# A change to a kernel

A Trainium2 kernel in Tile. Each change is traced through the code before it is run; then its result is given, and at the end why.

## The kernel

This version passes the check below.

~~~python
from contextlib import ExitStack
import concourse.bass as bass
import concourse.tile as tile
from concourse import mybir
from concourse.masks import make_identity
from concourse._compat import with_exitstack
F32 = mybir.dt.float32
F16 = mybir.dt.float16
BF16 = mybir.dt.bfloat16
I32 = mybir.dt.int32
F8 = mybir.dt.float8e4
AF = mybir.ActivationFunctionType
ALU = mybir.AluOpType
AX = mybir.AxisListType
PSUM = bass.MemoryType.PSUM
DRAM = bass.MemoryType.DRAM
P = 128
HEADS = 16
NK = 13
NS = NK // 2
QN = 30
KN = QN + NK - 1
QR = 32
KV = 3 * KN
GROUP = 4
GT = GROUP * P
MAXB = 18
PSB = 6
RING = 8 * P
QB = 32
Q_MAX = 7.5
Q_EPS = 1e-30
LN_EPS = 1e-5
F8_SCALE = 64.0
BELOW_ONE = 1.0 - 2.0 ** -24
MASKED = -1e38
XS = 4.0
PS = 1024.0
QO, KO, VO, PO, FO = 0, 512, 1024, 1536, 2048
@with_exitstack
def macaron_kernel(
    ctx: ExitStack,
    tc: tile.TileContext,
    x: bass.AP,
    qkv_w: bass.AP,
    qkv_b: bass.AP,
    rpb: bass.AP,
    proj_w: bass.AP,
    proj_b: bass.AP,
    ffn_w: bass.AP,
    ffn_b: bass.AP,
    out: bass.AP,
):
    nc = tc.nc
    n_batch, length, dim = x.shape
    xf = x.rearrange("b l c -> (b l) c")
    of = out.rearrange("b l c -> (b l) c")
    KC = dim // P
    D = dim // HEADS
    NB = dim // QB
    NREL = 2 * NK - 1
    NT = n_batch * length // P
    NG = length // GT
    QSCALE = D ** -0.5
    assert D == QB == 32 and KC == 4 and rpb.shape == (HEADS, NREL) and length % GT == 0
    const = ctx.enter_context(tc.tile_pool(name="const", bufs=1))
    dram = ctx.enter_context(tc.tile_pool(name="dram", bufs=2, space=DRAM))
    ps_m = ctx.enter_context(tc.tile_pool(name="ps_m", bufs=3, space=PSUM))
    ps_s = ctx.enter_context(tc.tile_pool(name="ps_s", bufs=1, space=PSUM))
    ps_v = ctx.enter_context(tc.tile_pool(name="ps_v", bufs=1, space=PSUM))
    xp = ctx.enter_context(tc.tile_pool(name="xp", bufs=20))
    yp = ctx.enter_context(tc.tile_pool(name="yp", bufs=1))
    sm = ctx.enter_context(tc.tile_pool(name="sm", bufs=2))
    q8p = ctx.enter_context(tc.tile_pool(name="q8p", bufs=1))
    hlp = ctx.enter_context(tc.tile_pool(name="hlp", bufs=1))
    xtp = ctx.enter_context(tc.tile_pool(name="xtp", bufs=3))
    x2p = ctx.enter_context(tc.tile_pool(name="x2p", bufs=2))
    vtp = ctx.enter_context(tc.tile_pool(name="vtp", bufs=2))
    ident = const.tile([P, P], F32, name="ident")
    make_identity(nc, ident)
    nudge = const.tile([P, 1], F32, name="nudge")
    nc.gpsimd.memset(nudge, -(2.0 ** -28) * (1 + 2.0 ** -10))
    least = const.tile([P, 2 * NB], F32, name="least")
    nc.vector.memset(least, F8_SCALE * XS * Q_EPS)
    p_scale = const.tile([P, MAXB], F32, name="p_scale")
    nc.vector.memset(p_scale, PS)
    minus_half = const.tile([P, 2], F32, name="minus_half")
    nc.gpsimd.memset(minus_half, -0.5)
    wt = const.tile([P, 2, KC, 5 * dim], F16, name="wt")
    half_ffn_b = const.tile([P, dim], F32, name="half_ffn_b")
    after_b = const.tile([P, dim], F32, name="after_b")
    qk_b = const.tile([P, 2, KC], F32, name="qk_b")
    coef = const.tile([P, 4], F32, name="coef")
    cf, cp, alpha = coef[:, 0:1], coef[:, 1:2], coef[:, 2:3]
    table = const.tile([P, 3, KC, KN], F32, name="table")
    halo = const.tile([P, KC, 2, 2, KN], F16, name="halo")
    def bc(t, n):
        return t.unsqueeze(2).to_broadcast([t.shape[0], t.shape[1], n])
    def blocks(t):
        return t.rearrange("p (n q) -> p n q", q=QB)
    def tie_to_lower(t):
        nc.vector.scalar_tensor_tensor(t, t, BELOW_ONE, t, ALU.mult, ALU.min)
        ti = t.bitcast(I32)
        nc.vector.tensor_scalar(ti, ti, 1, None, ALU.bitwise_or)
    def product(pm, lhs, rhs):
        n = 0
        for a, b in ((0, 1), (1, 0), (0, 0)):
            for c in range(KC):
                nc.tensor.matmul(
                    pm, lhs(a, c), rhs(b, c), start=(n == 0), stop=(n == 3 * KC - 1)
                )
                n += 1
    slots = {}
    def begin(slot, stage, rank=5):
        slots.setdefault(slot, []).append((rank, stage))
    def run_slot(slot):
        for _, stage in sorted(slots.pop(slot, ()), key=lambda e: e[0]):
            for n, rank in stage:
                begin(slot + n, stage, rank)
                break
    xs, ys = {}, {}
    def load(t):
        xs[t] = xp.tile([P, dim], F32, tag="x", name=f"x{t}")
        nc.sync.dma_start(out=xs[t], in_=xf[t * P : (t + 1) * P, :])
    def statistics(t, which, mv):
        st = sm.tile([P, 6], F32, tag=f"st{which}", name=f"st{which}_{t}")
        nc.vector.bn_stats(st, xs[t])
        nc.vector.bn_aggr(mv, st)
    def factors(t, which, mv, n=1):
        rs = sm.tile([P, n], F32, tag=f"rs{which}{n}", name=f"rs{which}_{t}")
        nc.gpsimd.tensor_scalar(
            rs, mv[:, :n, 1], XS ** -2, LN_EPS * XS ** -2, ALU.mult, ALU.add
        )
        nc.gpsimd.tensor_tensor(rs, rs, minus_half[:, :n], ALU.pow)
        nb = sm.tile([P, n], F32, tag=f"nb{which}{n}", name=f"nb{which}_{t}")
        if n == 1:
            nc.gpsimd.tensor_scalar(nb, mv[:, 0, 0:1], rs, -1.0, ALU.mult, ALU.mult)
        else:
            nc.gpsimd.tensor_tensor(nb, mv[:, :n, 0], rs, ALU.mult)
            nc.gpsimd.tensor_scalar(nb, nb, -1.0, None, ALU.mult)
        return rs, nb
    def high(y, hl):
        nc.scalar.copy(hl[:, :, 0, :], y)
    def low(y, hl, dst):
        nc.vector.tensor_tensor(hl[:, :, 1, :], y, hl[:, :, 0, :], ALU.subtract)
        nc.sync.dma_start_transpose(out=dst, in_=hl.rearrange("p u s k -> p (u s k)"))
    together = {}
    def enlist(slot, t, which):
        together.setdefault(slot, ([], []))[0].append((t, which))
    def moments(slot, t, which):
        tiles, mv = together[slot]
        if not mv:
            mv.append(sm.tile([P, 2, 2], F32, tag="mv", name=f"mv{slot}"))
        statistics(t, which, mv[0][:, tiles.index((t, which)), :])
    def quantised_norms(slot):
        tiles, mv = together.pop(slot)
        n = len(tiles)
        rs, nb = factors(slot, "q", mv[0], n)
        yield 1, 1
        y = yp.tile([P, 2, dim], F32, tag="yq", bufs=2, name=f"yq{slot}")[:, :n]
        for u, (t, _) in enumerate(tiles):
            nc.scalar.activation(
                y[:, u], xs[t], AF.Identity, bias=nb[:, u : u + 1], scale=rs[:, u : u + 1]
            )
        yield 1, 1
        yb = y.rearrange("p u (n q) -> p (u n) q", q=QB)
        sc = sm.tile([P, 2 * NB], F32, tag="sc", name=f"sc{slot}")[:, : n * NB]
        nc.vector.tensor_reduce(sc, yb, AX.X, ALU.max, apply_absolute_value=True)
        nc.vector.scalar_tensor_tensor(
            sc, sc, F8_SCALE / Q_MAX, least[:, : n * NB], ALU.mult, ALU.max
        )
        r = sm.tile([P, 2 * NB], F32, tag="r", name=f"r{slot}")[:, : n * NB]
        nc.vector.reciprocal(r, sc)
        yield 1, 1
        nc.gpsimd.tensor_tensor(yb, yb, bc(r, QB), ALU.mult)
        yield 1, 1
        q8 = q8p.tile([P, 2, dim], F8, tag="q8", name=f"q8_{slot}")[:, :n]
        nc.scalar.activation(q8, y, AF.Identity, bias=nudge, saturate=False)
        yield 1, 3
        nc.gpsimd.tensor_tensor(
            yb, q8.rearrange("p u (n q) -> p (u n) q", q=QB), bc(sc, QB), ALU.mult
        )
        yield 1, 3
        hl = hlp.tile([P, 2, 2, dim], F16, tag="hlq", name=f"hlq{slot}")[:, :n]
        high(y, hl)
        yield 1, 1
        xT = xtp.tile([P, 2, 2, KC, P], F16, tag="xT", name=f"xT{slot}")
        low(y, hl, xT[:, :n].rearrange("p u s c q -> p (u s c) q"))
        for u, (t, _) in enumerate(tiles):
            ys[t] = xT[:, u]
    def ffn(t, which):
        xT = ys.pop(t)
        pm = ps_m.tile([P, dim], F32, tag="mm", name=f"pm{which}_{t}")
        product(
            pm, lambda s, c: xT[:, s, c, :], lambda s, c: wt[:, s, c, FO : FO + dim]
        )
        yield 1, 8
        nc.vector.scalar_tensor_tensor(xs[t], pm, cf, xs[t], ALU.mult, ALU.add)
    def first_half(t):
        yield from ffn(t, "f1")
        mv = sm.tile([P, 1, 2], F32, tag="mvn2", name=f"mvn2_{t}")
        statistics(t, "n2", mv[:, 0, :])
        yield 2, 2
        rs, nb = factors(t, "n2", mv)
        yield 1, 2
        y = yp.tile([P, 1, dim], F32, tag="yn2", bufs=1, name=f"yn2_{t}")
        nc.scalar.activation(y[:, 0], xs[t], AF.Identity, bias=nb, scale=rs)
        hl = hlp.tile([P, 1, 2, dim], F16, tag="hln2", name=f"hln2_{t}")
        high(y, hl)
        yield 1, 2
        g, i = divmod(t, GROUP)
        if i == 0:
            x2[g] = x2p.tile([P, 2, KC, GROUP, P], F16, tag="x2", name=f"x2_{g}")
        low(y, hl, x2[g][:, :, :, i, :].rearrange("p s c q -> p (s c) q"))
    x2 = {}
    v_dram = {}
    def values(t):
        g, i = divmod(t, GROUP)
        b, in_batch = divmod(t * P, length)
        if in_batch == 0:
            v_dram[b] = dram.tile([2, length, dim], F16, tag="vd", name=f"vd{b}")
        xg = x2[g]
        pm = ps_m.tile([P, dim], F32, tag="mm", name=f"pmv_{t}")
        product(pm, lambda s, c: xg[:, s, c, i, :], lambda s, c: wt[:, s, c, VO : VO + dim])
        yield 1, 7
        vt = vtp.tile([P, 2, dim], F16, tag="vt", name=f"vt{t}")
        nc.scalar.copy(vt[:, 0, :], pm)
        nc.vector.tensor_tensor(vt[:, 1, :], pm, vt[:, 0, :], ALU.subtract)
        nc.sync.dma_start(
            out=v_dram[b][:, in_batch : in_batch + P, :].rearrange("s l c -> l s c"), in_=vt
        )
    n_blocks = -(-length // QN)
    def span(j):
        q0 = min(j * QN, length - QN)
        return q0, min(max(q0 - NS, 0), length - KN)
    def kind(j):
        return 1 if j == 0 else 2 if j == n_blocks - 1 else 0
    def late(j):
        return QR - QN if j == n_blocks - 1 else 0
    group_blocks = []
    done = 0
    for g in range(NG):
        first = done
        while done < n_blocks and span(done)[1] + KN <= (g + 1) * GT:
            done += 1
        assert done - first <= MAXB
        group_blocks.append((first, done))
    assert done == n_blocks
    n_items = n_batch * NG * KC
    qk, probs, stacks = {}, {}, {}
    def item_of(m):
        g, c = divmod(m, KC)
        return g // NG, g % NG, c
    def project_qk(m):
        b, g, c = item_of(m)
        xg = x2[b * NG + g]
        t = qkp.tile([P, 2, 2, KN + GT], F16, tag="qk", name=f"qk{m}")
        qk[m] = t
        pms = []
        def project(s):
            pm = ps_m.tile([P, GT], F32, tag="mm", name=f"pmqk{s}_{m}")
            pms.append(pm)
            o = (QO, KO)[s] + c * P
            product(
                pm,
                lambda a, kc: wt[:, a, kc, o : o + P],
                lambda a, kc: xg[:, a, kc].rearrange("p i q -> p (i q)"),
            )
        def put_high(s):
            bias = qk_b[:, s, c : c + 1]
            nc.scalar.activation(t[:, s, 0, KN:], pms[s], AF.Identity, bias=bias)
        def put_low(s):
            bias = qk_b[:, s, c : c + 1]
            nc.vector.scalar_tensor_tensor(
                t[:, s, 1, KN:], pms[s], bias, t[:, s, 0, KN:], ALU.add, ALU.subtract
            )
        project(0)
        yield 1, 5
        project(1)
        put_high(0)
        if g > 0:
            nc.scalar.copy(t[:, :, :, :KN], halo[:, c])
        yield 1, 6
        put_low(0)
        put_high(1)
        if c == KC - 1:
            del x2[b * NG + g]
        yield 1, 0
        put_low(1)
        yield 2, 8
        if g + 1 < NG:
            nc.scalar.copy(halo[:, c], t[:, :, :, GT:])
    def load_stack(b, g, pair):
        j0, j1 = group_blocks[g]
        st = vsp.tile([P, MAXB, 2 * P], F16, tag="vs", name=f"vs{b}_{g}_{pair}")
        stacks[b, g, pair] = st
        vd = v_dram[b]
        runs = []
        for j in range(j0, j1):
            k0 = span(j)[1]
            if runs and k0 == runs[-1][1] + runs[-1][2] * QN:
                runs[-1][2] += 1
            else:
                runs.append([j - j0, k0, 1])
        for r, s in enumerate((0, 0, 1)):
            for i, k0, n in runs:
                nc.sync.dma_start(
                    out=st[r * KN : (r + 1) * KN, i : i + n, :],
                    in_=bass.AP(
                        vd.tensor, vd.offset + (s * length + k0) * dim + pair * 2 * P,
                        [[dim, KN], [QN * dim, n], [1, 2 * P]],
                    ),
                )
    def softmax(m):
        b, g, c = item_of(m)
        j0, j1 = group_blocks[g]
        n = j1 - j0
        t = qk.pop(m)
        ps = ps_s.tile([P, 3, 2, 256], F32, tag="s", name=f"ps{m}")
        for i in range(n):
            q0, k0 = (KN + at - g * GT for at in span(j0 + i))
            q0 -= late(j0 + i)
            u, w = divmod(i, PSB)
            for part, sides in ((0, 2), (1, 1)):
                for h in range(4):
                    rows = slice(h * D, (h + 1) * D)
                    nc.tensor.matmul(
                        ps[rows, u, :sides, w * KN : (w + 1) * KN],
                        t[rows, 0, part, q0 : q0 + QR], t[rows, 1, :sides, k0 : k0 + KN],
                        start=part == 0, stop=part == 1,
                    )
        def pieces(i, e):
            while i < e:
                u, w = divmod(i, PSB)
                whole = max((e - i) // PSB, 1) if w == 0 else 1
                f = min(e, (u + whole) * PSB)
                yield slice(u, u + whole), slice(w, w + (f - i) // whole)
                i = f
        yield 1, 9
        sf = sfp.tile([P, MAXB, KN], F32, tag="sf", name=f"sf{m}")
        s4 = sf.rearrange("p (u w) k -> p u w k", w=PSB)
        p4 = ps[:, :, :, : PSB * KN].rearrange("p u a (w k) -> p a u w k", k=KN)
        first = 1 if kind(j0) == 1 else 0
        last = n - (1 if kind(j1 - 1) == 2 else 0)
        for i, e in ((0, first), (first, last), (last, n)):
            for u, w in pieces(i, e):
                o = s4[:, u, w, :]
                bias = table[:, kind(j0 + i), c, :].unsqueeze(1).unsqueeze(1).to_broadcast(o.shape)
                nc.vector.tensor_tensor(o, p4[:, 0, u, w, :], bias, ALU.add)
        for u, w in pieces(0, n):
            o = s4[:, u, w, :]
            nc.vector.tensor_tensor(o, o, p4[:, 1, u, w, :], ALU.add)
        yield 5, 2
        s = sf[:, :n, :]
        top = sm.tile([P, MAXB], F32, tag="top", name=f"top{m}")
        nc.vector.tensor_reduce(top[:, :n], s, AX.X, ALU.max)
        yield 1, 4
        nc.gpsimd.tensor_tensor(s, s, bc(top[:, :n], KN), ALU.subtract)
        yield 1, 9
        nc.scalar.activation(s, s, AF.Exp, scale=alpha)
        yield 1, 4
        total = sm.tile([P, MAXB], F32, tag="total", name=f"total{m}")
        nc.vector.tensor_reduce(total[:, :n], s, AX.X, ALU.add)
        nc.vector.reciprocal(total[:, :n], total[:, :n])
        nc.vector.tensor_tensor(total[:, :n], total[:, :n], p_scale[:, :n], ALU.mult)
        yield 1, 4
        nc.gpsimd.tensor_tensor(s, s, bc(total[:, :n], KN), ALU.mult)
        yield 2, 8
        p = p_tile
        ph = p[:, :n, :KN]
        nc.scalar.copy(ph, s)
        nc.scalar.copy(p[:, :n, 2 * KN : KV], ph)
        yield 1, 4
        nc.gpsimd.tensor_tensor(p[:, :n, KN : 2 * KN], s, ph, ALU.subtract)
        pT = ptp.tile([P, MAXB, P], F16, tag="pT", name=f"pT{m}")
        nc.sync.dma_start_transpose(out=pT[:, :n, :], in_=p[:, :n, :].rearrange("p n k -> p (n k)"))
        probs[m] = pT
    def attend(m):
        b, g, c = item_of(m)
        j0, j1 = group_blocks[g]
        n = j1 - j0
        pT = probs.pop(m)
        st = stacks[b, g, c // 2]
        col = (c % 2) * P
        per = n if n * QN <= 512 else -(-n // 2)
        pv = ps_v.tile([P, 2, 512], F32, tag="v", name=f"pv{m}")
        for i in range(n):
            u, w = divmod(i, per)
            r = late(j0 + i)
            for h in range(4):
                nc.tensor.matmul(
                    pv[h * D : (h + 1) * D, u, w * QN : (w + 1) * QN],
                    st[:KV, i, col + h * D : col + (h + 1) * D],
                    pT[:KV, i, h * QR + r : h * QR + r + QN],
                    start=True, stop=True,
                )
        runs = []
        for i in range(n):
            u, w = divmod(i, per)
            q0 = b * length + (j0 + i) * QN
            skip = b * length + span(j0 + i)[0]
            skip = q0 - skip
            at, q, e = w * QN + skip, q0, QN - skip
            while e:
                k = min(e, (q // RING + 1) * RING - q)
                r = runs[-1] if runs else None
                if r and r[0] == u and r[1] + r[3] == at and q % RING:
                    r[3] += k
                else:
                    runs.append([u, at, q, k])
                at, q, e = at + k, q + k, e - k
        if c % 2 == 1:
            del stacks[b, g, c // 2]
        yield 1, 0
        for u, at, q, k in runs:
            r = q % RING
            nc.scalar.activation(
                ring[:, 0, c, r : r + k], pv[:, u, at : at + k], AF.Copy, scale=1.0 / PS
            )
        yield 1, 0
        for u, at, q, k in runs:
            r = q % RING
            nc.vector.scalar_tensor_tensor(
                ring[:, 1, c, r : r + k], pv[:, u, at : at + k], 1.0 / PS, ring[:, 0, c, r : r + k],
                ALU.mult, ALU.subtract,
            )
    def project_out(t, slot):
        r = t * P % RING
        pm = ps_m.tile([P, dim], F32, tag="mm", name=f"pmo_{t}")
        product(
            pm, lambda s, c: ring[:, s, c, r : r + P], lambda s, c: wt[:, s, c, PO : PO + dim]
        )
        yield 1, 8
        nc.vector.scalar_tensor_tensor(xs[t], pm, cp, xs[t], ALU.mult, ALU.add)
        moments(slot, t, "n3")
    def second_half(t):
        yield from ffn(t, "f2")
        nc.sync.dma_start(out=of[t * P : (t + 1) * P, :], in_=xs.pop(t))
    STEP = 7
    F1, V, QK, SC, PV, OUT, F2 = 6, 2 * STEP + 1, 5 * STEP + 3, 6 * STEP, 8 * STEP + 3, 13 * STEP + 2, 12
    def add_bias(t, b):
        nc.gpsimd.tensor_tensor(xs[t], xs[t], b, ALU.add)
    def one(f, *args):
        f(*args)
        return
        yield
    free = (n_items - 1) * STEP + PV + 3
    for t in range(NT):
        k = t * STEP
        begin(k - 18, one(load, t), 0)
        enlist(k - 10, t, "n1")
        begin(k - 11, one(moments, k - 10, t, "n1"), 1)
        begin(k + F1, first_half(t))
        begin(k + V, values(t))
        begin(k + F1 - 1, one(add_bias, t, half_ffn_b), 8)
        at = k + OUT
        if at > free:
            at = free + 4 * ((at - free) // STEP)
        begin(at - 5, one(add_bias, t, after_b), 8)
        enlist(at + 2, t, "n3")
        begin(at, project_out(t, at + 2))
        begin(at + F2 - 6, one(add_bias, t, half_ffn_b), 8)
        begin(at + F2, second_half(t))
    for slot in together:
        begin(slot, quantised_norms(slot), 1)
    for m in range(n_items):
        k = m * STEP
        begin(k + QK, project_qk(m))
        begin(k + SC, softmax(m), 6)
        begin(k + PV, attend(m), 6)
    for n in range(n_batch * NG):
        k = n * GROUP * STEP
        b, g = divmod(n, NG)
        begin(k + 6 * STEP, one(load_stack, b, g, 0), 9)
        begin(k + 8 * STEP, one(load_stack, b, g, 1), 9)
    with tc.tile_pool(name="setup", bufs=1) as sp, tc.tile_pool(name="scratch", bufs=2) as scr:
        fw = sp.tile([P, KC, dim], F32, name="fw")
        b12 = sp.tile([3 * KC, P], F32, name="b12")
        rp = sp.tile([HEADS, NREL + 2 * (QR - 1)], F32, name="rp")
        for o in range(KC):
            nc.sync.dma_start(out=fw[:, o, :], in_=ffn_w[o * P : (o + 1) * P, :])
        nc.scalar.dma_start(out=half_ffn_b, in_=ffn_b.partition_broadcast(P))
        nc.scalar.dma_start(out=after_b, in_=proj_b.partition_broadcast(P))
        nc.scalar.dma_start(out=b12, in_=qkv_b.rearrange("(c p) -> c p", p=P))
        nc.gpsimd.memset(rp, 0.0)
        nc.scalar.dma_start(out=rp[:, QR - 1 : QR - 1 + NREL], in_=rpb)
        rows = {}
        sq = sp.tile([P, 5 * KC], F32, name="sq")
        first = min(slots)
        for slot in range(first, first + 2 * STEP, STEP):
            run_slot(slot)
        chunks = (8, 9, 10, 11, 0, 4, 1, 5, 2, 6, 3, 7, 12, 13, 14, 15)
        for o in chunks:
            w, i = (qkv_w, o) if o < 3 * KC else (proj_w, o - 3 * KC)
            rows[o] = xp.tile([P, dim], F32, tag="x", name=f"rows{o}")
            nc.sync.dma_start(out=rows[o], in_=w[i * P : (i + 1) * P, :])
        for o in (*range(4 * KC, 5 * KC), *chunks):
            src = fw[:, o - 4 * KC, :] if o >= 4 * KC else rows[o]
            junk = scr.tile([P, dim], BF16, tag="junk", name=f"junk{o}")
            nc.scalar.activation(junk, src, AF.Square, accum_out=sq[:, o : o + 1])
        ptb = ps_m.tile([P, 512], F32, tag="mm", name="ptb")
        nc.tensor.transpose(ptb[:, : 3 * KC], b12, ident[: 3 * KC, : 3 * KC])
        bT = sp.tile([P, 3 * KC], F32, name="bT")
        nc.vector.tensor_copy(bT, ptb[:, : 3 * KC])
        b2 = sp.tile([P, 3 * KC], F32, name="b2")
        nc.vector.scalar_tensor_tensor(b2, bT, 2.0 ** -8, bT, ALU.mult, ALU.mult)
        nc.vector.tensor_tensor(sq[:, : 3 * KC], sq[:, : 3 * KC], b2, ALU.add)
        top5 = sp.tile([P, 5], F32, name="top5")
        up = sp.tile([P, 5], F32, name="up")
        down = sp.tile([P, 5], F32, name="down")
        def powers(lo, hi):
            w = hi - lo
            nc.vector.tensor_reduce(
                top5[:, lo:hi], sq[:, lo * KC : hi * KC].rearrange("p (m c) -> p m c", c=KC),
                AX.X, ALU.max,
            )
            ptn = ps_m.tile([P, 512], F32, tag="mm", name=f"ptn{lo}")
            nc.tensor.transpose(ptn[:w, :P], top5[:, lo:hi], ident)
            most = sp.tile([w, 1], F32, name=f"most{lo}")
            nc.vector.tensor_reduce(most, ptn[:w, :P], AX.X, ALU.max)
            diag = sp.tile([w, w], F32, name=f"diag{lo}")
            nc.vector.tensor_scalar(diag, ident[:w, :w], most, 2.0, ALU.mult, ALU.mult)
            ones_w = sp.tile([w, P], F32, name=f"ones{lo}")
            nc.gpsimd.memset(ones_w, 1.0)
            pb = ps_m.tile([P, 512], F32, tag="mm", name=f"pb{lo}")
            nc.tensor.matmul(pb[:, :w], ones_w, diag, start=True, stop=True)
            e = sp.tile([P, w], I32, name=f"e{lo}")
            nc.vector.tensor_copy(e.bitcast(F32), pb[:, :w])
            nc.vector.tensor_scalar(e, e, 23, None, ALU.logical_shift_right)
            nc.vector.tensor_scalar(e, e, 131, None, ALU.add)
            nc.vector.tensor_scalar(e, e, 1, None, ALU.logical_shift_right)
            nc.vector.tensor_scalar(e, e, 97, None, ALU.max)
            u, d = up[:, lo:hi].bitcast(I32), down[:, lo:hi].bitcast(I32)
            nc.vector.tensor_scalar(u, e, -1, 264, ALU.mult, ALU.add)
            nc.vector.tensor_scalar(u, u, 23, None, ALU.logical_shift_left)
            nc.vector.tensor_scalar(d, e, -10, None, ALU.add)
            nc.vector.tensor_scalar(d, d, 23, None, ALU.logical_shift_left)
        powers(4, 5)
        nc.vector.tensor_scalar(cf, down[:, 4:5], 0.5 / XS, None, ALU.mult)
        nc.gpsimd.tensor_scalar(half_ffn_b, half_ffn_b, 0.5, None, ALU.mult)
        def put_weights(o, hl):
            return nc.sync.dma_start_transpose(
                out=wt.rearrange("p s c o -> p (s c) o")[:, :, o * P : (o + 1) * P],
                in_=hl.rearrange("p s k -> p (s k)"),
            )
        def small(name):
            return sp.tile([P, KC * NB], F32, name=name)
        w_abs, w_sc, w_hi, w_lo, w_r = (
            small(s) for s in ("w_abs", "w_sc", "w_hi", "w_lo", "w_r")
        )
        def split_scale():
            nc.vector.tensor_scalar(
                w_hi.bitcast(I32), w_sc.bitcast(I32), -4096, None, ALU.bitwise_and
            )
            nc.vector.tensor_tensor(w_lo, w_sc, w_hi, ALU.subtract)
        for o in range(KC):
            nc.vector.tensor_reduce(
                w_abs[:, o * NB : (o + 1) * NB], blocks(fw[:, o, :]), AX.X, ALU.max,
                apply_absolute_value=True,
            )
        nc.vector.tensor_scalar(w_sc, w_abs, 1.0 / Q_MAX, None, ALU.mult)
        split_scale()
        nc.vector.scalar_tensor_tensor(w_abs, w_hi, -Q_MAX, w_abs, ALU.mult, ALU.add)
        nc.vector.scalar_tensor_tensor(w_abs, w_lo, -Q_MAX, w_abs, ALU.mult, ALU.add)
        nc.vector.scalar_tensor_tensor(w_sc, w_abs, 1.0 / Q_MAX, w_sc, ALU.mult, ALU.add)
        nc.vector.tensor_scalar(w_sc, w_sc, Q_EPS, None, ALU.max)
        nc.vector.reciprocal(w_r, w_sc)
        split_scale()
        w_back = small("w_back")
        nc.vector.tensor_scalar(w_back, w_sc, up[:, 4:5], F8_SCALE, ALU.mult, ALU.mult)
        def large(name, o, dt=F32):
            return scr.tile(
                [P, NB, QB], dt, tag=name, bufs=3 if name == "wu_" else KC, name=f"{name}{o}"
            )
        for o in range(KC):
            fwb = blocks(fw[:, o, :])
            def per(t):
                return bc(t[:, o * NB : (o + 1) * NB], QB)
            qh, q0 = large("wqh_", o, F16), large("wq0_", o)
            nc.vector.tensor_tensor(qh, fwb, per(w_r), ALU.mult)
            for i, b in enumerate((w_hi, w_lo)):
                u = large("wu_", f"{o}_{i}")
                nc.gpsimd.tensor_tensor(u, qh, per(b), ALU.mult)
                nc.vector.tensor_tensor(fwb, fwb, u, ALU.subtract)
            nc.vector.tensor_tensor(q0, fwb, per(w_r), ALU.mult)
            nc.vector.tensor_tensor(q0, q0, qh, ALU.add)
            q0f = q0.rearrange("p n q -> p (n q)")
            tie_to_lower(q0f)
            w8 = large("w8_", o, F8)
            nc.scalar.activation(
                w8.rearrange("p n q -> p (n q)"), q0f, AF.Copy, scale=1.0 / F8_SCALE,
                saturate=False,
            )
            nc.gpsimd.tensor_tensor(fwb, w8, per(w_back), ALU.mult)
            hl = scr.tile([P, 2, dim], F16, tag="whl", bufs=4, name=f"whlf{o}")
            nc.scalar.copy(hl[:, 0, :], fw[:, o, :])
            nc.vector.tensor_tensor(hl[:, 1, :], fw[:, o, :], hl[:, 0, :], ALU.subtract)
            put_weights(4 * KC + o, hl)
        ctx.enter_context(tc.manual_schedule())
        def put_scaled(o):
            s = up[:, o // KC : o // KC + 1]
            hl = scr.tile([P, 2, dim], F16, tag="whl", bufs=4, name=f"whl{o}")
            nc.scalar.activation(hl[:, 0, :], rows[o], AF.Copy, scale=s)
            yield 1, 9
            nc.vector.scalar_tensor_tensor(
                hl[:, 1, :], rows[o], s, hl[:, 0, :], ALU.mult, ALU.subtract
            )
            put_weights(o, hl)
        su, sd = up, down
        tab = sp.tile([P, 1], F32, name="tab")
        vb = sp.tile([P, KC], F32, name="vb")
        def scales():
            powers(0, 4)
            nc.vector.tensor_scalar(cp, sd[:, 2:3], sd[:, 3:4], 1.0 / XS, ALU.mult, ALU.mult)
            nc.vector.tensor_scalar(
                alpha, sd[:, 0:1], sd[:, 1:2], QSCALE * XS ** -2, ALU.mult, ALU.mult
            )
            nc.vector.tensor_scalar(
                tab, su[:, 0:1], su[:, 1:2], XS ** 2 / QSCALE, ALU.mult, ALU.mult
            )
            for s in (0, 1):
                nc.vector.tensor_scalar(
                    qk_b[:, s, :], bT[:, s * KC : (s + 1) * KC], su[:, s : s + 1], XS,
                    ALU.mult, ALU.mult,
                )
            nc.vector.tensor_scalar(
                vb, bT[:, 2 * KC :], su[:, 2:3], XS, ALU.mult, ALU.mult
            )
        def attention_bias():
            vbx = sp.tile([P, 2, KC, P], F16, name="vbx")
            nc.scalar.copy(vbx[:, 0], bc(vb, P))
            nc.vector.tensor_tensor(vbx[:, 1], bc(vb, P), vbx[:, 0], ALU.subtract)
            yield 1, 9
            pmb = ps_m.tile([P, dim], F32, tag="mm", name="pmb")
            product(pmb, lambda s, c: vbx[:, s, c, :], lambda s, c: wt[:, s, c, PO : PO + dim])
            yield 1, 9
            nc.vector.scalar_tensor_tensor(after_b, pmb, cp, after_b, ALU.mult, ALU.add)
        W = NREL + 2 * (QR - 1)
        rd = dram.tile([HEADS, QR, W], F32, tag="rd", name="rd")
        nc.sync.dma_start(out=rd, in_=rp.unsqueeze(1).to_broadcast([HEADS, QR, W]))
        shifted = sp.tile([P, KC, KN + NK - 1], F32, name="shifted")
        for h in range(4):
            nc.sync.dma_start(
                out=shifted[h * QR : (h + 1) * QR],
                in_=bass.AP(
                    rd.tensor, rd.offset + h * QR * W + QR - 1,
                    [[W - 1, QR], [4 * QR * W, KC], [1, KN + NK - 1]],
                ),
            )
        mask = sp.tile([QR, 3, KN], F32, name="mask")
        nc.gpsimd.memset(mask, 0.0)
        def keep(k, lo, hi, base, key, query):
            nc.gpsimd.affine_select(
                mask[:, k, lo:hi], mask[:, k, lo:hi], pattern=[[key, hi - lo]],
                compare_op=ALU.is_ge, fill=MASKED, base=base + key * lo, channel_multiplier=query,
            )
        keep(0, 0, KN, 0, 1, -1)
        keep(0, 0, KN, NK - 1, -1, 1)
        keep(1, 0, KN, NS, 1, -1)
        keep(1, NK, KN, NS, -1, 1)
        skip = QR - QN
        keep(2, 0, KN, NK - 1 + NS - skip, -1, 1)
        keep(2, 0, KN - NK, -NS + skip, 1, -1)
        masks = sp.tile([P, 3, KN], F32, name="masks")
        for h in range(4):
            nc.sync.dma_start(out=masks[h * QR : (h + 1) * QR], in_=mask)
        def put_table():
            for k, at in enumerate((NS, NK - 1, skip)):
                nc.vector.scalar_tensor_tensor(
                    table[:, k], shifted[:, :, at : at + KN], tab[:P],
                    masks[:, k : k + 1, :].to_broadcast([P, KC, KN]), ALU.mult, ALU.add,
                )
        begin(-11, one(scales), 9)
        for i, o in enumerate(chunks):
            begin(-9 + 2 * i, put_scaled(o), 9)
        begin(28, attention_bias(), 9)
        begin(26, one(put_table), 9)
        slot = first
        while slot < QK:
            run_slot(slot)
            slot += 1
    att = ctx.enter_context(tc.tile_pool(name="att", bufs=1))
    qkp = ctx.enter_context(tc.tile_pool(name="qkp", bufs=2))
    sfp = ctx.enter_context(tc.tile_pool(name="sfp", bufs=2))
    ptp = ctx.enter_context(tc.tile_pool(name="ptp", bufs=2))
    vsp = ctx.enter_context(tc.tile_pool(name="vsp", bufs=2))
    ring = att.tile([P, 2, KC, RING], F16, name="ring")
    p_tile = att.tile([P, MAXB, P], F16, name="p")
    nc.gpsimd.memset(p_tile, 0.0)
    while slots:
        run_slot(slot)
        slot += 1
_INS = [
    "L0_attn_x", "L0_attn_qkv_w", "L0_attn_qkv_b", "L0_attn_rpb", "L0_attn_proj_w",
    "L0_attn_proj_b", "L0_ffn_weight", "L0_ffn_bias",
]
def kernel(**inputs):
    import numpy as _np
    import concourse.bacc as _bacc
    from concourse.bass_utils import run_bass_kernel_spmd as _run
    nc = _bacc.Bacc("TRN2", target_bir_lowering=False, num_devices=1)
    arrays, args = {}, []
    for name in _INS:
        a = _np.ascontiguousarray(inputs[name])
        arrays[f"in_{name}_dram"] = a
        args.append(
            nc.dram_tensor(
                f"in_{name}_dram", a.shape, mybir.dt.from_np(a.dtype), kind="ExternalInput"
            ).ap()
        )
    shape = inputs["L0_attn_x"].shape
    args.append(nc.dram_tensor("out_dram", shape, F32, kind="ExternalOutput").ap())
    with tile.TileContext(nc, schedule_with_timeline_sim=True) as tc:
        macaron_kernel(tc, *args)
    r = _run(nc, [arrays], core_ids=[0])
    return r.results[0]["out_dram"]
~~~

## The check

Each version is built for the chip and then run in the instruction-level simulator with its race detector on. The run must end, and the outputs must be finite and agree with the reference within bounds. A version can fail by a data race, a semaphore race, a deadlock, NaN or inf, wrong values, a read of memory that it has not written, or a refusal by the build. The simulator fills memory that was never written with NaN and refuses most reads of bytes that still belong to an earlier tile. Tile gives a tile its slot at its first write; tiles of one tag take their slots in the order in which the code first writes them, while other ready work may be reordered; a deadlock over slots is found when the kernel is built.

## Change 1, to the kernel above

~~~diff
--- before.py
+++ after.py
@@ -438,13 +438,28 @@
         nc.sync.dma_start(out=of[t * P : (t + 1) * P, :], in_=xs.pop(t))
     STEP = 7
     F1, V, QK, SC, PV, OUT, F2 = 6, 2 * STEP + 1, 5 * STEP + 3, 6 * STEP, 8 * STEP + 3, 13 * STEP + 2, 12
-    def add_bias(t, b):
-        nc.gpsimd.tensor_tensor(xs[t], xs[t], b, ALU.add)
+    def add_bias(t, b, idle=True):
+        engine = nc.gpsimd if idle else nc.vector
+        engine.tensor_tensor(xs[t], xs[t], b, ALU.add)
     def one(f, *args):
         f(*args)
         return
         yield
-    free = (n_items - 1) * STEP + PV + 3
+    def out_slot(t):
+        g, i = divmod(t, GROUP)
+        ready = (g * GROUP + KC - 1) * STEP + PV + 3
+        if g == NT // GROUP - 1:
+            return ready + i
+        if g == NT // GROUP - 2:
+            return ready + 4 + 4 * i
+        return t * STEP + OUT
+    def second_slot(t):
+        left = NT - t
+        if left <= GROUP:
+            return out_slot(t) + 12
+        if left <= GROUP + 2:
+            return out_slot(NT - 1) + 3 + GROUP - left
+        return out_slot(t) + (F2 + 2 if left <= 2 * GROUP else F2)
     for t in range(NT):
         k = t * STEP
         begin(k - 18, one(load, t), 0)
@@ -452,15 +467,13 @@
         begin(k - 11, one(moments, k - 10, t, "n1"), 1)
         begin(k + F1, first_half(t))
         begin(k + V, values(t))
-        begin(k + F1 - 1, one(add_bias, t, half_ffn_b), 8)
-        at = k + OUT
-        if at > free:
-            at = free + 4 * ((at - free) // STEP)
+        begin(k + F1, one(add_bias, t, half_ffn_b), 8)
+        at = out_slot(t)
         begin(at - 5, one(add_bias, t, after_b), 8)
         enlist(at + 2, t, "n3")
         begin(at, project_out(t, at + 2))
-        begin(at + F2 - 6, one(add_bias, t, half_ffn_b), 8)
-        begin(at + F2, second_half(t))
+        begin(at + 6, one(add_bias, t, half_ffn_b, NT - t > GROUP), 8)
+        begin(second_slot(t), second_half(t))
     for slot in together:
         begin(slot, quantised_norms(slot), 1)
     for m in range(n_items):
~~~

### Trace

1. Hunks in order.
 - `add_bias` gains `idle`; the engine is Pool or Vector, on SBUF `xs[t]`.
 - `free` is removed. `out_slot` and `second_slot` are new; they place `project_out`, the "n3" norms and `second_half`. They touch `ring`, `ps_m` tag "mm", `sm`, `yp` tag "yq" and `xtp` tag "xT".
 - The first `half_ffn_b` addition moves from k+5 to k+6, rank 8.
 - The second addition goes to at+6, on Vector for the last four tiles. `second_half` goes to `second_slot(t)`.

2. Does the moved first bias still precede the FFN update? `first_half` issues its matmuls at k+6, rank 5, reading `ys`, not `xs`. Its `scalar_tensor_tensor(xs[t], pm, cf, xs[t], ...)` follows `yield 1, 8`, so it sits at k+7. The n1 activation reads `xs[t]` at k-9. The bias at k+6 falls between the two, as the math needs.

3. Is Vector legal for the second bias? Both inputs and the output are F32 SBUF tiles from partition 0, so the quadrants match. The normalising activation reads `xs` at at+3 and the bias comes at at+6. The FFN update is at second_slot+1, at least at+13. Legal and in place.

4. Numbers. With KC = GROUP = 4, n_items = NT. PV = 59 and OUT = 93. Let T = 7·NT.
 - Old tail: free = T+55. NT-5 ran at T+55, then T+59, T+63, T+67, T+71, each four slots apart.
 - New last group: ready = T-28+21+62 = T+55, so tiles run at T+55, 56, 57, 58, one slot apart.
 - New group before it: ready = T+27, so tiles run at T+31, 35, 39, 43.

5. Is the ring filled when `project_out(NT-5)` reads it at T+43? A group keeps only blocks with `span(done)[1] + KN <= (g + 1) * GT`, so q0+36 must not exceed the boundary. Tile i=3 of a group that is not the last of its batch therefore needs the next group's first block. The last group's channels c=2 and c=3 are attended from 7(NT-2)+59 = T+45 and T+52, after T+43. The ordinary path gives i=3 the slot 28g+114 against the needed 28g+110. The new one gives 28g+99.

6. This needs NG > 1, and `length` is not printed. The assertion `done - first <= MAXB` rejects 1024 (35 blocks, 16 then 19) and 1536 (52 blocks, last group 19). It accepts 512 (18) and 2048 (16, 17, 18, 18). The branch `per = n if n * QN <= 512` would be dead at 512, where n is always 18, and `halo` would be unused. The printed code therefore points to NG > 1. At 2048, group 2 stops at block 50, query 1529, so queries 1530..1535 of tile NT-5 take c=2,3 from ring columns left by queries 1024 earlier. These are written and finite, so six rows would be wrong. If length is 512 this place is sound.

7. Pairing of norms: can three tiles share one `together` slot, whose tiles hold two? The n3 slots are T+33, 37, 41, 45 and T+57..60. The preceding ordinary tile NT-9 gives T+32, and the last n1 slot is T-17. All are distinct, so n = 1 for each of these n3 slots.

8. Buffers of the norm chain, with s = at+2. `y` (tag "yq", `bufs=2`) is first written by the ScalarE activation at s+1. It is read by `high` at s+6 and by `low` at s+7. For a spacing of 4, the first tile covers s+1..s+7, the second starts at s+5 and the third at s+9. Two slots exactly suffice, as in the old tail.

9. Spacing 1, s0 = T+57. y0 is written at s0+1 and y1 at s0+2. y2 is first written at s0+3, when both slots are held. y0 is released only after `low(0)` at s0+7. What must happen before that?
 - The q8 activation of tile 0, on ScalarE at s0+4.
 - `high(0)`, `nc.scalar.copy`, on ScalarE at s0+6.
 - Then the Vector subtraction.
 Both ScalarE instructions are written after y2's activation, on the same engine. The Trainium skill's page on the PSUM buffer calls the ScalarE queue strict FIFO.

10. Could the scheduler let the q8 activation pass y2's activation? These stages run after `ctx.enter_context(tc.manual_schedule())`, whose name and hand-made slots and ranks say that the written order is kept. Its body is not printed. If order is kept, the cycle is closed: y2 activation → release of y0 → `low(0)` → `high(0)` → behind y2 activation on ScalarE. If ready work could overtake, this would only stall.

11. Other tags in the same stretch. `sc` (bufs 2) lives s+2..s+5. The third is first written by Vector at s0+4, before tile 0's last Pool read at s0+5. That read needs q8 from ScalarE, which is already behind the block. `xT` (bufs 3) is written at s+7. The fourth comes at T+67, rank 1, before `second_half(NT-4)` at T+67, rank 5, frees the first. That one crosses engines (SP against PE), and the PE matmuls that free the slot need nothing that SP issues behind it, so alone it closes no queue cycle.

12. PSUM "mm" (bufs 3) in the tail: each `project_out` holds its bank from at to at+1, so at most two overlap. `second_half` at T+59 and T+60 adds up to two. At T+59 before the updates there may be pmo(NT-1) at T+58 and pmf2(NT-6): two live. At T+60 pmf2(NT-6) is read at rank 8 after pmf2(NT-5) is taken at rank 5, again two. It fits.

13. Ranking. The yq cycle is met when the kernel is built and does not depend on `length`. It rests on manual scheduling keeping the written order. The early ring read would show only at the comparison, as finite wrong rows, if the build were to succeed. The forecast is a slot deadlock in the last group's norms, with wrong values as the next most likely outcome.

Verdict before the run: it deadlocks (chance of passing: 7 in 100).

### Result

The version deadlocked.

~~~text
DeadlockException: Deadlock detected!
Tile yq933_48192 (needed by I-48193, InstActivation from kernel.py::162) is waiting for a slot of tag 'yq' of pool 'yp' (bufs=2); all of that tag's slots are held by yq928_47964, yq929_47971.
If the tiles on a line above must be live at the same time, raise bufs= for their tag or give some of them another tag.
  line 726, in kernel: with tile.TileContext(nc, schedule_with_timeline_sim=True) as tc:
~~~

## Trying a fix

The message says that `yq933` waits in its ScalarE activation while `yq928` and `yq929` hold both "yq" slots. With T = 896 these are the norm slots T+37, T+32 and T+33, so tiles NT-7, NT-9 and NT-8, not the last group of step 9. `return ready + 4 + 4 * i` puts NT-8 one slot behind ordinary NT-9. `yq933` is written at 934, but `high` of 928 stands at 934 with rank 3, behind it on ScalarE, and `low` at 935. A repair needs every second norm at least seven slots apart. The last group's spacing of 1 breaks this too. More buffers would need up to seven live tiles, so the spacing is mended. Step 5's early ring read of NT-5 is mended in the same lines.

~~~diff
--- before.py
+++ after.py
@@ -450,7 +450,7 @@
         ready = (g * GROUP + KC - 1) * STEP + PV + 3
         if g == NT // GROUP - 1:
-            return ready + i
+            return ready + 3 + (STEP * i + 1) // 2
         if g == NT // GROUP - 2:
-            return ready + 4 + 4 * i
+            return ready + (STEP + 4 * i if i < GROUP - 1 else GROUP * STEP)
         return t * STEP + OUT
     def second_slot(t):
~~~

The norms now fall at T+32, 36, 40, 44, 57, 60, 64, 67 and 71; any two steps cover at least seven slots, so `low` precedes the reuse of its slot. NT-5 projects at T+55, after the ring is filled. The new risk is PSUM "mm" at T+70 and T+71, where three tiles are live in three banks, and the "xT" reuse at T+71, one slot after `second_half(NT-6)`. Both counts fit, so a pass is likely. Chance of passing: 86 in 100.

The patched version passed the check.

The pass confirms the new spacing; the patched version was not run on a chip. The patch cures the fault but gives up the last group's one-slot spacing: NT-1 projects at T+69, against T+58 in the change and T+71 before it. "Up to seven live tiles" is false: at spacing 1 at most four. Seven slots are margin: at six the write already follows `high` on ScalarE. The ring repair, stated as fact, rests on the unprinted `length`; no run tested it alone, and at 512 it only delays NT-5.

## Why change 1 failed

The deciding rule is in the message: with `bufs=2`, a third first write waits until a holder is released. Under `manual_schedule` the ScalarE write stays ahead of the copy, on that same queue, which the release needs. Before the change the ordinary norms stood seven slots apart and the tail's four, so any two steps covered at least eight slots, and each third write came after the first tile's `low`.

On a chip. The build stops while the instructions are being ordered, so no program exists and nothing reaches a chip.

The trace in hindsight. The forecast named a `yq` slot cycle, but at the wrong tiles. Step 9's mechanism is right, yet the build stopped earlier.

Step 8, "Two slots exactly suffice", is false for this stretch: step 7's T+32 was left out, and first writes fall at T+33, T+34 and T+38 while the first release is at T+39.

Step 13, "a slot deadlock in the last group's norms", is false of what the build met: the last group's norms are T+57 to T+60 (953 to 956).

The result supports step 10's reading that written order is kept. Step 6 rests on the unprinted `length`, and neither run settles it, since the patched version reads the ring for NT-5 only at T+55.

To carry over. When a change replaces a uniform stage spacing by separate formulas per group, lay out the slots across each seam between formulas as well as within each group, ranks included, and count live tiles per tag. Where a first write finds every slot held, check whether the release needs an instruction that stands behind that write on its queue.
